# A change to a kernel

A Trainium2 kernel in raw Bass. Each change is traced through the code before it is run; then its result is given, and at the end why.

## The inputs

From the reference program:

~~~python
kernel_name = 'mk_adaln_d2_jaxref_r4_621a87'
~~~

The reference program's inputs, by name, type and shape:

~~~text
L0_attn_x: float32 [4, 1024, 256]
L0_attn_W_in: float32 [256, 1024]
L0_attn_conv_w: float32 [512, 4]
L0_attn_conv_b: float32 [512]
L0_attn_W_x: float32 [512, 33]
L0_attn_dt_w: float32 [512]
L0_attn_dt_b: float32 [512]
L0_attn_A_log: float32 [512, 16]
L0_attn_D: float32 [512]
L0_attn_W_out: float32 [512, 256]
L0_ffn_Wr: float32 [256, 8]
L0_ffn_W1: float32 [8, 256, 384]
L0_ffn_W2: float32 [8, 384, 256]
L0_ffn_W3: float32 [8, 256, 384]
L0_c: float32 [4, 256]
L0_wmod: float32 [256, 1536]
L1_attn_Wqkv: float32 [3072, 256]
L1_attn_Wo: float32 [256, 1024]
L1_ffn_gate_w: float32 [16, 256]
L1_ffn_w1: float32 [16, 256, 512]
L1_ffn_w2: float32 [16, 512, 256]
L1_c: float32 [4, 256]
L1_wmod: float32 [256, 1536]
~~~

## The kernel

This version passes the check below. Parts that the changes do not touch are left out, as marked.

~~~python
from contextlib import ExitStack
import numpy as np
import concourse.bass as bass
from concourse import mybir
ALU = mybir.AluOpType
ACT = mybir.ActivationFunctionType
F32 = mybir.dt.float32
U32, I32 = mybir.dt.uint32, mybir.dt.int32
AX_X = mybir.AxisListType.X
P = 128
B, T, E = 4, 1024, 256
TILES = B * T // P
TPB = T // P
KE = E // P
EPS_LN = 1e-5
DI, NS, DC = 512, 16, 4
MD = DI // P
CH = 512
CPB = T // CH
CT = CH // P
# ... lines 21 to 23 left out
RING_B = 2
EXPERTS0, H0 = 8, 384
# ... lines 26 to 37 stand in the diff
    pass
class Semaphores:
    def __init__(self, nc, prefix):
        self.nc, self.prefix, self.taken = nc, prefix, []
    def __enter__(self):
        return self
    def __call__(self, name):
        self.taken.append(self.nc.alloc_semaphore(self.prefix + name))
        return self.taken[-1]
    def __exit__(self, *failure):
        if not any(failure):
            self.nc.clear_and_free_semaphores(self.taken)
            self.nc.all_engine_barrier()
def link_on(eng, sem):
    count = [0]
    def link(ins):
        count[0] += 1
        ins.then_inc(sem, 1)
        eng.wait_ge(sem, count[0])
# ... lines 57 to 90 left out
def phase_mamba(nc, d, sh):
    with ExitStack() as ctx:
        sb = lambda name, shape: ctx.enter_context(nc.sbuf_tensor(name, shape, F32))
        ps = lambda name, shape: ctx.enter_context(nc.psum_tensor(name, shape, F32))
        sem = ctx.enter_context(Semaphores(nc, "ss_"))
        CHUNKS, HALVES, GH = B * CPB, MD // 2, NS // 2
        HS, GS = 2 * NS, 4
        GC = HALVES * GH
        OWN = (1, 5)
        PE_GROUPS = (0, 2, 3, 1, 4, 6, 5, 7)
        OTHER = tuple(g for g in range(GH) if g not in OWN)
        NO, NV = len(OWN), len(OTHER)
        RING_DA, RING_DBX, RING_H, RING_B, RING_C = 4, 3, 6, 2, 3
# ... lines 104 to 122 left out
        y_ps = [ps(f"y_ps{i}", [P, CH]) for i in range(2)]
# ... lines 124 to 129 left out
        mod_rows = own_h[0:6 * B].rearrange("p n m t -> p (n m t)")[:, 0:2 * E].rearrange("p (l e) -> p l e", l=2)
# ... lines 131 to 140 left out
        S = {n: sem(n) for n in names}
        b_loaded = [sem(f"b_loaded{i}") for i in range(RING_B)]
        c_loaded = [sem(f"c_loaded{i}") for i in range(RING_C)]
        x_in = [sem(f"x_in{i}") for i in range(6)]
        wmod_in, small_in, main_in, z_in = [sem("wmod_in0"), sem("wmod_in1")], sem("small_in"), sem("main_in"), sem("z_in")
        block = ctx.enter_context(nc.Block())
# ... lines 147 to 161 left out
        zeros_over = lambda tiles: sh.zeros[:].rearrange("p (o e) -> p o e", o=1).broadcast_to([P, tiles, E])
        @block.sync
        def _(sp):
# ... lines 165 to 174 left out
            def load_c(c, hf, g):
# ... lines 176 to 182 left out
                        sp.wait_ge(S["hc_ready"], hc_at(bc, bh * HS + bg * GS + GS - 1) + 1)
                if hf == 0 and g == 0:
# ... lines 185 to 194 stand in the diff
            xt = token_tiles(d["L0_attn_x"])
            w_in = d["L0_attn_W_in"].rearrange("(k p) f -> p k f", p=P)
            sp.dma_start(c_t[:], d["cT"]).then_inc(S["c_in"], 16)
            sp.dma_start(sh.x[:, 0:CT], xt[:, 0:CT]).then_inc(x_in[0], 16)
# ... lines 199 to 216 left out
            sp.dma_start(d["mod_rows"].rearrange("l j b e -> (j b) l e"), mod_rows).then_inc(S["mod_stored"], 16)
# ... lines 218 to 224 stand in the diff
                    hf, g = i // GH, i % GH
                    if i == GC - 2 and c + 1 < CHUNKS:
                        store_rows(c + 1)
                    if i + 1 < GC:
                        if c or i:
                            load_b(c, (i + 1) // GH, (i + 1) % GH)
                    elif c + 1 < CHUNKS:
# ... lines 232 to 242 stand in the diff
                pe.wait_ge(wmod_in[l], 16)
# ... lines 244 to 497 left out
                nc.scalar.copy(sh.x[:, tile:tile + 2, :], proj_ps[pair][:].rearrange("p (i e) -> p i e", i=2)).then_inc(S["out_added"], 1)
# ... lines 499 to 660 left out
                nc.vector.scalar_tensor_tensor(out=var, in0=var, scalar=1.0 / E, in1=dif, op0=ALU.mult, op1=ALU.add).then_inc(S["var_ready"], 1)
# ... lines 662 to 777 left out
def phase_route(nc, d, sh):
    NE = EXPERTS0
    RT = 4
    with ExitStack() as ctx:
        sb = lambda name, shape, dt=F32: ctx.enter_context(nc.sbuf_tensor(f"rt_{name}", shape, dt))
        ps = lambda name, shape: ctx.enter_context(nc.psum_tensor(f"rt_{name}", shape, F32))
        sem = ctx.enter_context(Semaphores(nc, "rt_"))
# ... lines 785 to 791 stand in the diff
        cand = sb("cand", [P, TILES, NE])
        rank = sb("rank", [P, TILES, NE])
        mask = sb("mask", [P, 2, TILES, NE])
        both = sb("both", [P, TILES, NE])
        iota_e = sb("iota_e", [P, TILES, NE])
        top = sb("top", [P, 2, TILES])
        idx = sb("idx", [P, TILES])
# ... lines 799 to 802 left out
        before = sb("before", [P, NE, TILES])
# ... lines 804 to 807 left out
        offs = sb("offs", [P, NE])
# ... lines 809 to 823 stand in the diff
        def _(sp):
            load_mods(sp, d, sh, 0, 1, mods_in)
            sp.dma_start(gate_w[:], d["L0_ffn_Wr"].rearrange("(k p) n -> p k n", p=P)).then_inc(gate_in, 16)
# ... lines 827 to 837 stand in the diff
            nc.gpsimd.memset(ones[:], 1.0).then_inc(pool_chain, 1)
            pool.wait_ge(pool_chain, 2)
            nc.gpsimd.affine_select(out=tri[:], in_=tri[:], compare_op=ALU.is_gt, fill=0.0, base=0, pattern=[[1, P]],
                                    channel_multiplier=-1).then_inc(consts_ready, 1)
            nc.gpsimd.iota(iota_e[:], pattern=[[0, TILES], [1, NE]], base=0, channel_multiplier=0,
                           allow_small_or_imprecise_dtypes=True).then_inc(consts_ready, 1)
            nc.gpsimd.memset(run_on[:], 1.0).then_inc(pool_chain, 1)
            pool.wait_ge(pool_chain, 3)
# ... lines 846 to 859 stand in the diff
            nc.scalar.activation(sh.var[:], sh.var[:], ACT.Sqrt).then_inc(std_ready, 1)
            with act.Fori(0, B) as b:
                for j in range(TPB):
                    act.wait_ge(row_turned, b * TPB + j + 1 + TPB)
                    act.wait_ge(logits_done, b * TPB + j + 1)
                    nc.scalar.copy(h_tr[:, j % RT], turned[j % RT][:]).then_inc(turn_copied, 1)
                act.wait_ge(logits_done, b * TPB + TPB + RT)
                nc.scalar.copy(logits[:, bass.ds(b * TPB, TPB), :], logit_ps[:]).then_inc(logits_copied, 1)
            act.wait_ge(logits_copied, B + 1)
            act.sem_inc(score_ready, 1)
            act.wait_ge(gap_ready, 1)
            nc.scalar.activation(sh.weight[:, 1], sh.weight[:, 1], ACT.Exp).then_inc(exp_ready, 1)
        @block.tensor
        def _(pe):
# ... lines 874 to 901 left out
            pe.wait_ge(masks_ready, 1)
# ... lines 903 to 908 stand in the diff
            finish_stats(nc, dve, link, sh, var_ready, std_ready)
            dve.wait_ge(mods_in, 16)
            def row_free(b, j):
                dve.wait_ge(row_turned, b * TPB + j + 1)
                if j % CT == 0:
                    dve.wait_ge(rows_copied[j // CT], b * 16 + 1)
# ... lines 915 to 933 stand in the diff
            link(nc.vector.tensor_tensor_scan(flat(before[:]), flat(run_on[:]), flat(total[:]), 0.0, ALU.mult, ALU.add))
            link(nc.vector.tensor_copy(count[:], before[:, :, TILES - 1]))
# ... lines 936 to 946 left out
            link(nc.vector.tensor_copy(sh.owner_i[:], owner[:]))
            link(nc.vector.tensor_tensor(cand[:], rank[:], offs[:].rearrange("p (o e) -> p o e", o=1).broadcast_to([P, TILES, NE]), ALU.add))
# ... lines 949 to 959 stand in the diff
        sb = lambda name, shape: ctx.enter_context(nc.sbuf_tensor(f"e0_{name}", shape, F32))
# ... lines 961 to 980 stand in the diff
        def tiles(eng, body):
            for r in range(U):
                body(r, r, 0)
            with eng.Fori(1, LOOPS - 1) as q:
                for r in range(U):
                    body(q * U + r, r, q)
            for r in range(U):
                body(TILES0 - U + r, r, LOOPS - 1)
        exists = lambda j: not isinstance(j, int) or 0 <= j < TILES0
        early = lambda j, n: isinstance(j, int) and j < n
# ... lines 991 to 1015 stand in the diff
                pe.wait_ge(x_in[r], q * 16 + 16)
                if not early(j, 1):
                    pe.wait_ge(x_copied, j)
# ... lines 1019 to 1046 left out
            def body(j, r, q):
                hidden(j, r)
                if exists(j - 1):
                    turn_p(j - 1, (r - 1) % U)
                if exists(j + 1):
                    turn_x(j + 1, (r + 1) % U, q + (r + 1) // U)
                if exists(j - 2):
                    output(j - 2, (r - 2) % U)
# ... lines 1055 to 1061 left out
        def _(act):
            def copy_x(j, r):
# ... lines 1064 to 1066 left out
                nc.scalar.copy(xt[:, r % 2], x_ps[:]).then_inc(x_copied, 1)
            def silu(j, r):
                act.wait_ge(h_done, j + 1)
# ... lines 1070 to 1092 stand in the diff
                dve.wait_ge(p_turned, j + 1)
                if not early(j, 2):
                    dve.wait_ge(y_done, j - 1)
                nc.vector.tensor_copy(pt[:, r % 2], p_ps[:]).then_inc(p_copied, 1)
            def multiply(j, r):
                dve.wait_ge(silu_done, j + 1)
# ... lines 1099 to 1110 stand in the diff
    with ExitStack() as ctx:
        sb = lambda name, shape: ctx.enter_context(nc.sbuf_tensor(f"e1_{name}", shape, F32))
        ps = lambda name, shape: ctx.enter_context(nc.psum_tensor(f"e1_{name}", shape, F32))
        sem = ctx.enter_context(Semaphores(nc, "e1_"))
        w1 = sb("w1", [P, 2, KE, F1])
        w2 = sb("w2", [P, 2, MF1, E])
        xs = sb("xs", [P, 2, S1, E])
        xt = sb("xt", [P, KE, CAP1])
        hid = sb("hid", [P, MF1, CAP1])
        ys = sb("ys", [P, 2, S1, E])
        x_ps = [ps(f"x_ps{i}", [P, KE, P]) for i in range(2)]
        h_ps = [ps(f"h_ps{i}", [P, HALF]) for i in range(4)]
        y_ps = [ps(f"y_ps{i}", [P, E]) for i in range(2)]
        w1_in, w2_in, x_in, y_out = ([sem(f"{n}{i}") for i in range(2)] for n in ("w1_in", "w2_in", "x_in", "y_out"))
        mods_in = sem("mods_in")
        x_turned, x_copied, h_done, h_act, y_done, y_copied = (sem(n) for n in "x_turned x_copied h_done h_act y_done y_copied".split())
        block = ctx.enter_context(nc.Block())
# ... lines 1128 to 1136 left out
        exists = lambda e: not isinstance(e, int) or e < EXPERTS1
        early = lambda e, n: isinstance(e, int) and e < n
# ... lines 1139 to 1141 left out
            def load(e, r, q):
                if not early(e, 2):
                    sp.wait_ge(x_turned, (e - 1) * S1)
                sp.dma_start(xs[:, r], d["slots1"][bass.ds(e * CAP1, CAP1), :].rearrange("(t p) f -> p t f", p=P)).then_inc(x_in[r], 16)
                if not early(e, 2):
                    sp.wait_ge(y_done, (e - 1) * S1)
                one = bass.ds(e, 1)
                sp.dma_start(w1[:, r], d["L1_ffn_w1"][one].rearrange("o (k p) f -> p (o k) f", p=P)).then_inc(w1_in[r], 16)
                sp.dma_start(w2[:, r], d["L1_ffn_w2"][one].rearrange("o (m p) f -> p (o m) f", p=P)).then_inc(w2_in[r], 16)
            def body(e, r, q):
                sp.wait_ge(y_copied, (e + 1) * S1)
                sp.dma_start(d["outs1"][bass.ds(e * CAP1, CAP1), :].rearrange("(t p) f -> p t f", p=P), ys[:, r]).then_inc(y_out[r], 16)
                if exists(e + 2):
                    load(e + 2, r, q + 1)
# ... lines 1156 to 1192 left out
            def body(e, r, q):
                hidden(e, r, q)
                for t in range(S1):
                    if exists(e + 1):
                        turn_x(e + 1, 1 - r, q + r, t)
                    output(e, r, q, t)
# ... lines 1199 to 1202 left out
        def _(act):
            def body(e, r, q):
                for n in range(NH):
                    m, part = n // 2, n % 2
                    act.wait_ge(h_done, e * NH + n + 1)
                    if n == 0 and not early(e, 1):
                        act.wait_ge(y_done, e * S1)
                    nc.scalar.activation(hid[:, m, part * HALF:(part + 1) * HALF], h_ps[n % 4][:], ACT.Gelu).then_inc(h_act, 1)
            experts(act, body)
# ... lines 1212 to 1218 left out
            def body(e, r, q):
                for t in range(S1):
                    if exists(e + 1):
                        copy_x(e + 1, 1 - r, t)
                    dve.wait_ge(y_done, e * S1 + t + 1)
                    if t == 0 and not early(e, 2):
                        dve.wait_ge(y_out[r], q * 16)
                    nc.vector.tensor_copy(ys[:, r, t, :], y_ps[(r + t) % 2][:]).then_inc(y_copied, 1)
# ... lines 1227 to 1230 left out
    R = 4
    with ExitStack() as ctx:
        sb = lambda name, shape: ctx.enter_context(nc.sbuf_tensor(f"cb_{name}", shape, F32))
        sem = ctx.enter_context(Semaphores(nc, "cb_"))
        y = sb("y", [P, R, 2, E])
        tmp = sb("tmp", [P, 2, E])
        gathered = [sem(f"gathered{r}") for r in range(R)]
        x_ready, chain = sem("x_ready"), sem("chain")
        out_stored = sem("out_stored")
        block = ctx.enter_context(nc.Block())
        @block.gpsimd
        def _(pool):
            for i in range(TILES):
                if i >= R:
                    pool.wait_ge(x_ready, i - R + 1)
                for k in range(2):
                    nc.gpsimd.indirect_dma_start(out=y[:, i % R, k, :], out_offset=None, in_=d["outs1"],
                                                 in_offset=bass.IndirectOffsetOnAxis(ap=sh.slot_of[:, k, i:i + 1], axis=0)
                                                 ).then_inc(gathered[i % R], 16)
        @block.vector
        def _(dve):
            with dve.Fori(0, B) as b:
                for j in range(TPB):
                    tile, r, t = b * TPB + j, j % R, tmp[:, j % 2, :]
                    dve.wait_ge(gathered[r], b * (32 * TPB // R) + 32 * (j // R + 1))
                    nc.vector.tensor_scalar(t, y[:, r, 0, :], sh.weight[:, 0, bass.ds(tile, 1)], None, ALU.mult).then_inc(chain, 1)
                    dve.wait_ge(chain, tile * 3 + 1)
                    nc.vector.scalar_tensor_tensor(out=t, in0=y[:, r, 1, :], scalar=sh.weight[:, 1, bass.ds(tile, 1)], in1=t,
                                                   op0=ALU.mult, op1=ALU.add).then_inc(chain, 1)
                    dve.wait_ge(chain, tile * 3 + 2)
                    nc.vector.tensor_tensor(t, t, sh.mods[:, 2, b, :], ALU.mult).then_inc(chain, 1)
                    dve.wait_ge(chain, tile * 3 + 3)
                    nc.vector.tensor_tensor(sh.x[:, tile, :], sh.x[:, tile, :], t, ALU.add).then_inc(x_ready, 1)
        @block.sync
        def _(sp):
            out = token_tiles(d["out"])
            parts = TILES // CT
            for i in range(parts):
                sp.wait_ge(x_ready, (i + 1) * CT)
                sp.dma_start(out[:, i * CT:(i + 1) * CT], sh.x[:, i * CT:(i + 1) * CT]).then_inc(out_stored, 16)
            sp.wait_ge(out_stored, 16 * parts)
def phase_attention(nc, d, sh):
    R = 2
# ... lines 1274 to 1276 left out
    PAIRS, NE = TPB // 2, EXPERTS1
    PIECES = 3 * CPB
    with ExitStack() as ctx:
        sb = lambda name, shape: ctx.enter_context(nc.sbuf_tensor(f"at_{name}", shape, F32))
        ps = lambda name, shape: ctx.enter_context(nc.psum_tensor(f"at_{name}", shape, F32))
        sem = ctx.enter_context(Semaphores(nc, "at_"))
# ... lines 1283 to 1291 stand in the diff
        v = sb("v", [P, 2, TPB, DH])
# ... lines 1293 to 1307 left out
        chances, cand, rank, both, iota_e, scores = (sb(n, [P, TPB, NE]) for n in "chances cand rank both iota_e scores".split())
        mask = sb("mask", [P, 2, TPB, NE])
        run_on, plus, before = (sb(n, [P, NE, TPB]) for n in "run_on plus before".split())
# ... lines 1311 to 1320 stand in the diff
        block = ctx.enter_context(nc.Block())
        ADD = tuple(1 + 3 * j for j in range(TPB))
# ... lines 1323 to 1327 left out
        def batches(eng, body):
            body(0, True, False)
            with eng.Fori(1, B - 1) as b:
                body(b, False, False)
# ... lines 1332 to 1354 stand in the diff
                                    pattern=[[-1, P]], channel_multiplier=1).then_inc(S["later_set"], 1)
# ... lines 1356 to 1367 left out
            def scatter(rb):
                pool.wait_ge(S["slots_ready"], rb + 1)
                for j in range(TPB):
                    i = rb * TPB + j
                    for k in range(2):
# ... lines 1373 to 1381 stand in the diff
                    pool.sem_inc(S["rows_left"], 1)
            scatter(B - 1)
            pool.wait_ge(S["scattered"], 2 * TILES * 16)
# ... lines 1385 to 1392 left out
            pe.sem_inc(S["row_turned"], 4)
# ... lines 1394 to 1420 left out
                nc.tensor.matmul(qk_ps[:, TPB * NE:2 * TPB * NE], ones[:], both[:], start=True, stop=True).then_inc(S["ranked"], 1)
# ... lines 1422 to 1576 left out
                chance(B - 1, pair)
# ... lines 1578 to 1595 stand in the diff
                stat = lambda i: sh.stats[:, at, i]
                mean, dif, var = sh.mean[:, at], sh.dif[:, at], sh.var[:, at]
                count = [0]
                def link(ins):
                    count[0] += 1
                    ins.then_inc(S[f"stats{which}_chain"], 1)
                    dve.wait_ge(S[f"stats{which}_chain"], nb * STATS_OPS + count[0])
# ... lines 1603 to 1621 left out
                dve.wait_ge(S["r_half_ready"], tile + 1)
# ... lines 1623 to 1647 left out
                    v.tensor_tensor(both[:], mask[:, 0], mask[:, 1], ALU.add).then_inc(S["masks_ready"], 1)
# ... lines 1649 to 1671 left out
                v.tensor_copy(sh.slot_of[:, :, bass.ds(rb * TPB, TPB)], slot[:]).then_inc(S["slots_ready"], 1)
# ... lines 1673 to 1681 left out
            def normalise_rows(nb, j):
# ... lines 1683 to 1685 left out
                dve.wait_ge(S["row_turned"], tile + 1)
                nc.vector.scalar_tensor_tensor(out=rows[:, j % 4, :], in0=sh.x[:, tile, :], scalar=sh.mean[:, bass.ds(tile, 1)],
                                               in1=sh.mods[:, 1, nb, :], op0=ALU.subtract, op1=ALU.mult).then_inc(S["half_ready"], 1)
# ... lines 1689 to 1699 stand in the diff
            dve.wait_ge(S["route_in"], 32)
            dve.wait_ge(S["consts_ready"], 9)
            dve.wait_ge(S["later_set"], 2)
            def batch(b, first_batch, last_batch):
# ... lines 1704 to 1736 left out
                for n in range(N + 4):
                    if n >= 4:
# ... lines 1739 to 1745 stand in the diff
                            invert(b + 1)
# ... lines 1747 to 1769 left out
                    nc.vector.tensor_tensor(gated[:, t % 2, :], bank(t)[:, 0:E], sh.mods[:, 2, b, :], ALU.mult).then_inc(S["out_added"], 1)
                    dve.wait_ge(S["out_added"], tile + 2)
                    nc.vector.tensor_tensor(sh.x[:, tile, :], sh.x[:, tile, :], gated[:, t % 2, :], ALU.add).then_inc(S["chain"], 1)
                    dve.wait_ge(S["chain"], tile + 1)
                    nc.vector.bn_stats(sh.stats[:, tile, :], sh.x[:, tile, :]).then_inc(S["stats2_in"], 1)
# ... lines 1775 to 1784 left out
def program(nc, d):
    sh = Shared()
    with ExitStack() as ctx:
        sb = lambda name, shape, dt=F32: ctx.enter_context(nc.sbuf_tensor(name, shape, dt))
        sh.x = sb("x", [P, TILES, E])
        sh.mods = sb("mods", [P, 3, B, E])
        sh.ident = sb("ident", [P, P])
        sh.stats = sb("stats", [P, TILES, 6])
# ... lines 1793 to 1799 stand in the diff
            sh.w_in = sl("w_in", [P, KE, 2 * DI])
            sh.w_out = sl("w_out", [P, MD, E])
            sh.w_x = sl("w_x", [P, MD, 1 + 2 * NS])
            sh.w_delta = sl("w_delta", [P, MD, P])
# ... lines 1804 to 1814 stand in the diff
            phase_route(nc, d, sh)
# ... lines 1816 to 1820 left out
          "L0_ffn_Wr", "L0_ffn_W1", "L0_ffn_W2", "L0_ffn_W3", "L1_ffn_w1", "L1_ffn_w2"]
# ... lines 1822 to 1829 stand in the diff
def lay_out(inputs):
# ... lines 1831 to 1848 left out
    for n, shape in _SCRATCH.items():
# ... lines 1850 to 1859 left out
~~~

## The check

Each version is built for the chip and then run in the instruction-level simulator with its race detector on. The run must end, and the outputs must be finite and agree with the reference within bounds. A version can fail by a data race, a semaphore race, a deadlock, NaN or inf, wrong values, a read of memory that it has not written, or a refusal by the build. The simulator fills memory that was never written with NaN and refuses most reads of bytes that still belong to an earlier tile.

## Change 1, to the kernel above

~~~diff
--- before.py
+++ after.py
@@ -26,12 +26,14 @@
 MH0 = H0 // P
 SLOTS0 = 2 * B * T + EXPERTS0 * P
 TILES0 = SLOTS0 // P
+META = 4
+ROW = E + META
 HEADS, DH = 8, 128
 EXPERTS1, F1 = 16, 512
 MF1 = F1 // P
 CAP1 = int(1.25 * B * T * 2 / EXPERTS1)
 SLOTS1 = EXPERTS1 * CAP1 + P
-FILL0, FILL1 = TILES0 // (B * CPB), EXPERTS1 * CAP1 // P // (B * CPB)
+FILL1 = EXPERTS1 * CAP1 // P // (B * CPB)
 def token_tiles(ap):
     return ap.rearrange("b (j p) e -> p (b j) e", p=P)
 class Shared:
@@ -185,10 +187,13 @@
                     sp.wait_ge(S["bc_stored"], c * 16 + 16)
                 sp.dma_start(c_all[:, at % RING_C], d["bc_rows"][c, NS + 2 * g:NS + 2 * g + 2].partition_broadcast(P)).then_inc(c_loaded[at % RING_C], 16)
             def fill(c, g):
-                rows, n, tiles = (d["slots0"], g, 3) if g < FILL0 // 3 else (d["slots1"], g - FILL0 // 3, 2)
-                first_row = c * ((FILL0 if g < FILL0 // 3 else FILL1) * P) + n * tiles * P
-                part = rows[first_row:first_row + tiles * P, :].rearrange("(a p) e -> p a e", p=P)
-                sp.dma_start(part, zeros_over(tiles)).then_inc(S["filled"], 16)
+                first_row = c * (FILL1 * P) + g * 2 * P
+                part = d["slots1"][first_row:first_row + 2 * P, :].rearrange("(a p) e -> p a e", p=P)
+                sp.dma_start(part, zeros_over(2)).then_inc(S["filled"], 16)
+            def store_x(c):
+                sp.wait_ge(S["out_added"], (c + 1) * 2)
+                rows = d["sums0"][c * CH:(c + 1) * CH, :].rearrange("(j p) e -> p j e", p=P)
+                sp.dma_start(rows, sh.x[:, c * CT:(c + 1) * CT]).then_inc(sh.x_stored, 16)
             def load_w(b):
                 sp.wait_ge(S["out_done"], b * CPB * 2)
                 sp.dma_start(sh.w_out[:], d["L0_attn_W_out"].rearrange("(k p) f -> p k f", p=P)).then_inc(S["w_loaded"], 16)
@@ -218,7 +223,7 @@
             sp.wait_ge(S["mod_stored"], 16)
             sp.dma_start(sh.mods[:, 2], d["mod_rows"][0, 2].partition_broadcast(P)).then_inc(S["g_in"], 16)
             sp.wait_ge(S["zeros_set"], 1)
-            for rows in (d["slots1"][FILL1 * P * CHUNKS:], d["outs1"][EXPERTS1 * CAP1:]):
+            for rows in (d["slots1"][FILL1 * P * CHUNKS:], d["outs1"][EXPERTS1 * CAP1:], d["sums0"][B * T:]):
                 sp.dma_start(rows.rearrange("(a p) e -> p a e", p=P), zeros_over(rows.shape[0] // P)).then_inc(S["filled"], 16)
             for c in range(CHUNKS):
                 for i in range(GC):
@@ -232,11 +237,14 @@
                         load_b(c + 1, 0, 0)
                     if c or i:
                         load_c(c, hf, g)
-                    if i % 2:
+                    if i % 2 and i // 2 < FILL1 // 2:
                         fill(c, i // 2)
+                    if c and i == GC - 3:
+                        store_x(c - 1)
                     if i == 5 and c and c % CPB == 0:
                         load_w(c // CPB)
-            sp.wait_ge(S["filled"], 16 * (GH * CHUNKS + 2))
+            sp.wait_ge(S["filled"], 16 * (FILL1 // 2 * CHUNKS + 3))
+            store_x(CHUNKS - 1)
         @block.tensor
         def _(pe):
             def mod_product(l):
@@ -785,7 +793,12 @@
         gate_w = sb("gate_w", [P, KE, NE])
         half = sb("half", [P, 4, E])
         row8 = sb("row8", [P, TPB, E])
-        h_rows = sb("h_rows", [P, TILES, E])
+        meta, token, spare = sb("meta", [P, TILES, META]), sb("token", [P, TILES]), sb("spare", [P, 1])
+        lane, block_at = sb("lane", [P, P]), sb("block_at", [P, TILES0])
+        hot_lane, hot_block = sb("hot_lane", [P, 2, 2, TPB, P]), sb("hot_block", [P, 2, 2, TPB, TILES0])
+        slot_i = sb("slot_i", [P, 2, TILES], I32)
+        lane_of, block_of = sb("lane_of", [P, 2, TILES]), sb("block_of", [P, 2, TILES])
+        held, empty = sb("held", [P, TILES0]), sb("empty", [P, TILES0])
         h_tr = sb("h_tr", [P, RT, KE, P])
         logits = sb("logits", [P, TILES, NE])
         scores = sb("scores", [P, TILES, NE])
@@ -809,15 +822,17 @@
         slot = sb("slot", [P, 2, TILES])
         wsum = sb("wsum", [P, TILES])
         tiles_at = sb("tiles_at", [P, TILES0])
-        owner = sb("owner", [P, TILES0])
+        owner = sh.owner
         turned = [ps(f"turned{i}", [P, KE, P]) for i in range(RT)]
         logit_ps = ps("logit_ps", [P, TPB, NE])
         tri_ps, tot_ps = ps("tri_ps", [P, TILES, NE]), ps("tot_ps", [P, TILES, NE])
+        held_ps = ps("held_ps", [P, TILES0])
         (mods_in, gate_in, var_ready, std_ready, chain, half_ready, row_ready, row_turned, turn_copied, logits_done,
-         logits_copied, consts_ready, score_ready, masks_ready, ranked, gap_ready, exp_ready, slots_ready, scattered, pool_chain) = (
+         logits_copied, consts_ready, score_ready, masks_ready, ranked, gap_ready, exp_ready, meta_ready, meta_stored, lane_hot, block_hot, held_done,
+         pool_chain) = (
             sem(n) for n in ("mods_in gate_in var_ready std_ready chain half_ready row_ready row_turned turn_copied logits_done "
                              "logits_copied consts_ready score_ready masks_ready ranked gap_ready exp_ready "
-                             "slots_ready scattered pool_chain").split())
+                             "meta_ready meta_stored lane_hot block_hot held_done pool_chain").split())
         rows_copied = [sem(f"rows_copied{th}") for th in range(CPB)]
         block = ctx.enter_context(nc.Block())
         @block.sync
@@ -827,11 +842,18 @@
             with sp.Fori(0, B) as b:
                 for th in range(CPB):
                     sp.wait_ge(row_ready, b * TPB + (th + 1) * CT + 4)
-                    sp.dma_start(h_rows[:, bass.ds(b * TPB + th * CT, CT), :], row8[:, th * CT:(th + 1) * CT, :]).then_inc(rows_copied[th], 16)
+                    rows = d["rows0"][bass.ds(b * T + th * CH, CH), 0:E].rearrange("(j p) e -> p j e", p=P)
+                    sp.dma_start(rows, row8[:, th * CT:(th + 1) * CT, :]).then_inc(rows_copied[th], 16)
             for e in range(EXPERTS0):
                 for i, name in enumerate(("L0_ffn_W1", "L0_ffn_W3")):
                     sp.dma_start(sh.w13[:, e, i], d[name][e].rearrange("(k p) f -> p k f", p=P)).then_inc(sh.e0_w_in, 16)
                 sp.dma_start(sh.w2_0[:, e], d["L0_ffn_W2"][e].rearrange("(m p) f -> p m f", p=P)).then_inc(sh.e0_w_in, 16)
+            sp.wait_ge(meta_ready, 1)
+            with nc.allow_non_contiguous_dma(reason="four numbers a row"):
+                sp.dma_start(d["rows0"][:, E:].rearrange("(t p) c -> p t c", p=P), meta[:]).then_inc(meta_stored, 16)
+            for th in range(CPB):
+                sp.wait_ge(rows_copied[th], 16 * B + 1)
+            sp.wait_ge(meta_stored, 16)
         @block.gpsimd
         def _(pool):
             nc.gpsimd.memset(tri[:], 1.0).then_inc(pool_chain, 1)
@@ -846,14 +868,14 @@
             nc.gpsimd.memset(run_on[:, :, 0:1], 0.0).then_inc(consts_ready, 1)
             nc.gpsimd.iota(tiles_at[:], pattern=[[P, TILES0]], base=0, channel_multiplier=0,
                            allow_small_or_imprecise_dtypes=True).then_inc(consts_ready, 1)
-            pool.wait_ge(slots_ready, 1)
-            for th in range(CPB):
-                pool.wait_ge(rows_copied[th], 16 * B + 1)
-            for i in range(TILES):
-                for k in range(2):
-                    nc.gpsimd.indirect_dma_start(out=d["slots0"], out_offset=bass.IndirectOffsetOnAxis(ap=sh.slot_of[:, k, i:i + 1], axis=0),
-                                                 in_=h_rows[:, i, :], in_offset=None).then_inc(scattered, 16)
-            pool.wait_ge(scattered, 2 * TILES * 16)
+            for dst, pattern, base, step in ((token, [[P, TILES]], 1, 1), (spare, [[0, 1]], B * T + 1, 1), (lane, [[1, P]], 0, 0),
+                                             (block_at, [[1, TILES0]], 0, 0)):
+                nc.gpsimd.iota(dst[:], pattern=pattern, base=base, channel_multiplier=step,
+                               allow_small_or_imprecise_dtypes=True).then_inc(consts_ready, 1)
+            of_token = lambda b: token[:, b * TPB:(b + 1) * TPB].rearrange("p (k t o) -> p k t o", k=1, o=1).broadcast_to([P, 2, TPB, TILES0])
+            for b in range(B):
+                pool.wait_ge(block_hot, 2 * b + 1)
+                nc.gpsimd.tensor_tensor(hot_block[:, b % 2], hot_block[:, b % 2], of_token(b), ALU.mult).then_inc(block_hot, 1)
         @block.scalar
         def _(act):
             act.wait_ge(var_ready, 1)
@@ -903,6 +925,14 @@
             pe.wait_ge(consts_ready, 1)
             nc.tensor.matmul(tri_ps[:], tri[:], both[:], start=True, stop=True).then_inc(ranked, 1)
             nc.tensor.matmul(tot_ps[:], ones[:], both[:], start=True, stop=True).then_inc(ranked, 1)
+            for b in range(B):
+                pe.wait_ge(lane_hot, b + 1)
+                pe.wait_ge(block_hot, 2 * b + 2)
+                for k in range(2):
+                    for j in range(TPB):
+                        last = nc.tensor.matmul(held_ps[:], hot_lane[:, b % 2, k, j, :], hot_block[:, b % 2, k, j, :],
+                                                start=(b == 0 and k == 0 and j == 0), stop=(b == B - 1 and k == 1 and j == TPB - 1))
+                last.then_inc(held_done, 1)
         @block.vector
         def _(dve):
             link = link_on(dve, chain)
@@ -915,19 +945,26 @@
             norm_rows(nc, dve, sh, half, row8, half_ready, row_ready, row_free)
             over = lambda a: a.rearrange("p (t o) -> p t o", o=1).broadcast_to([P, TILES, NE])
             dve.wait_ge(score_ready, 1)
-            dve.wait_ge(consts_ready, 4)
+            dve.wait_ge(consts_ready, 8)
             values = logits
             for k in range(2):
                 link(nc.vector.tensor_reduce(top[:, k], values[:], AX_X, ALU.max))
                 link(nc.vector.tensor_tensor(cand[:], values[:], over(top[:, k]), ALU.is_lt))
                 link(nc.vector.scalar_tensor_tensor(out=cand[:], in0=cand[:], scalar=float(NE), in1=iota_e[:], op0=ALU.mult, op1=ALU.add))
-                link(nc.vector.tensor_reduce(idx[:], cand[:], AX_X, ALU.min))
-                link(nc.vector.tensor_tensor(mask[:, k], iota_e[:], over(idx[:]), ALU.is_equal))
+                chosen = meta[:, :, 3] if k == 0 else idx[:]
+                link(nc.vector.tensor_reduce(chosen, cand[:], AX_X, ALU.min))
+                link(nc.vector.tensor_tensor(mask[:, k], iota_e[:], over(chosen), ALU.is_equal))
                 if k == 0:
                     link(nc.vector.scalar_tensor_tensor(out=scores[:], in0=mask[:, 0], scalar=-3e38, in1=values[:], op0=ALU.mult, op1=ALU.add))
                     values = scores
             nc.vector.tensor_tensor(both[:], mask[:, 0], mask[:, 1], ALU.add).then_inc(masks_ready, 1)
             nc.vector.tensor_tensor(sh.weight[:, 1], top[:, 1], top[:, 0], ALU.subtract).then_inc(gap_ready, 1)
+            link(nc.vector.tensor_copy(meta[:, :, 0], token[:]))
+            dve.wait_ge(exp_ready, 1)
+            link(nc.vector.tensor_scalar(wsum[:], sh.weight[:, 1], 1.0, None, ALU.add))
+            link(nc.vector.reciprocal(sh.weight[:, 0], wsum[:]))
+            link(nc.vector.tensor_tensor(meta[:, :, 2], sh.weight[:, 1], sh.weight[:, 0], ALU.mult))
+            nc.vector.tensor_tensor(meta[:, :, 1], sh.weight[:, 0], meta[:, :, 2], ALU.subtract).then_inc(meta_ready, 1)
             dve.wait_ge(ranked, 2)
             link(nc.vector.tensor_copy(total[:], tot_ps[:].rearrange("p t e -> p e t")))
             flat = lambda a: a.rearrange("p e t -> p (e t)")
@@ -949,11 +986,25 @@
             for k in range(2):
                 link(nc.vector.tensor_tensor(scores[:], mask[:, k], cand[:], ALU.mult))
                 link(nc.vector.tensor_reduce(slot[:, k], scores[:], AX_X, ALU.add))
-            nc.vector.tensor_copy(sh.slot_of[:], slot[:]).then_inc(slots_ready, 1)
-            dve.wait_ge(exp_ready, 1)
-            link(nc.vector.tensor_scalar(wsum[:], sh.weight[:, 1], 1.0, None, ALU.add))
-            link(nc.vector.reciprocal(sh.weight[:, 0], wsum[:]))
-            link(nc.vector.tensor_tensor(sh.weight[:, 1], sh.weight[:, 1], sh.weight[:, 0], ALU.mult))
+            link(nc.vector.tensor_copy(slot_i[:], slot[:]))
+            link(nc.vector.tensor_scalar(slot_i[:], slot_i[:], 7, None, ALU.arith_shift_right))
+            link(nc.vector.tensor_copy(block_of[:], slot_i[:]))
+            link(nc.vector.scalar_tensor_tensor(out=lane_of[:], in0=block_of[:], scalar=float(-P), in1=slot[:], op0=ALU.mult, op1=ALU.add))
+            wide = lambda a, b, n: a[:, :, b * TPB:(b + 1) * TPB].rearrange("p k (t o) -> p k t o", o=1).broadcast_to([P, 2, TPB, n])
+            every = lambda a, n: a[:].rearrange("p (k t o) -> p k t o", k=1, t=1).broadcast_to([P, 2, TPB, n])
+            for b in range(B):
+                if b >= 2:
+                    dve.wait_ge(held_done, b - 1)
+                nc.vector.tensor_tensor(hot_block[:, b % 2], wide(block_of, b, TILES0), every(block_at, TILES0), ALU.is_equal).then_inc(block_hot, 1)
+                nc.vector.tensor_tensor(hot_lane[:, b % 2], wide(lane_of, b, P), every(lane, P), ALU.is_equal).then_inc(lane_hot, 1)
+            dve.wait_ge(held_done, B)
+            link(nc.vector.tensor_scalar(sh.gather_i[:], held_ps[:], -1.0, 0.0, ALU.add, ALU.max))
+            link(nc.vector.tensor_copy(held[:], held_ps[:]))
+            link(nc.vector.tensor_scalar(empty[:], held[:], 0.0, None, ALU.is_equal))
+            link(nc.vector.scalar_tensor_tensor(out=empty[:], in0=empty[:], scalar=spare[:, 0:1], in1=held[:], op0=ALU.mult, op1=ALU.add))
+            link(nc.vector.tensor_scalar(sh.add_i[:], empty[:], -1.0, None, ALU.add))
+            for b in range(1, B):
+                link(nc.vector.tensor_scalar(sh.later[:, b - 1], held[:], float(b * T), None, ALU.is_gt))
 def phase_experts0(nc, d, sh):
     U = 4
     with ExitStack() as ctx:
@@ -961,20 +1012,20 @@
         ps = lambda name, shape: ctx.enter_context(nc.psum_tensor(f"e0_{name}", shape, F32))
         sem = ctx.enter_context(Semaphores(nc, "e0_"))
         w13, w2 = sh.w13, sh.w2_0
-        xs = sb("xs", [P, U, E])
+        xs = sb("xs", [P, U, ROW])
         xt = sb("xt", [P, 2, KE, P])
         act_h = sb("act_h", [P, 2, H0])
         prod = sb("prod", [P, 2, H0])
         pt = sb("pt", [P, 2, MH0, P])
-        ys = sb("ys", [P, U, E])
+        ys, gate_row, weight = sb("ys", [P, U, E]), sb("gate_row", [P, U, E]), sb("weight", [P, U])
         x_ps = ps("x_ps", [P, KE, P])
         h_ps = [ps(f"h_ps{i}", [P, H0]) for i in range(2)]
         g_ps = [ps(f"g_ps{i}", [P, H0]) for i in range(2)]
         p_ps = ps("p_ps", [P, MH0, P])
         y_ps = ps("y_ps", [P, E])
-        x_in, y_out = [sem(f"x_in{i}") for i in range(U)], [sem(f"y_out{i}") for i in range(U)]
-        x_turned, x_copied, h_done, silu_done, prod_done, p_turned, p_copied, y_done, y_copied = (
-            sem(n) for n in "x_turned x_copied h_done silu_done prod_done p_turned p_copied y_done y_copied".split())
+        x_in = [sem(f"x_in{i}") for i in range(U)]
+        x_turned, x_copied, h_done, silu_done, prod_done, p_turned, p_copied, y_done, y_copied, steps_set, weight_chain, gate_chain, added = (
+            sem(n) for n in "x_turned x_copied h_done silu_done prod_done p_turned p_copied y_done y_copied steps_set weight_chain gate_chain added".split())
         block = ctx.enter_context(nc.Block())
         LOOPS = TILES0 // U
         assert TILES0 % U == 0
@@ -991,25 +1042,30 @@
         @block.sync
         def _(sp):
             sp.dma_start(sh.w_qkv[:], d["wqkvT"].rearrange("(k p) (h c f) -> p k h c f", p=P, h=HEADS, c=3)).then_inc(sh.att_w_in, 16)
-            def load(j, r):
-                if not early(j, U):
-                    sp.wait_ge(x_turned, j - U + 1)
-                sp.dma_start(xs[:, r], d["slots0"][bass.ds(j * P, P), :]).then_inc(x_in[r], 16)
-            def store(j, r):
-                sp.wait_ge(y_copied, j + 1)
-                sp.dma_start(d["outs0"][bass.ds(j * P, P), :], ys[:, r]).then_inc(y_out[r], 16)
-            def body(j, r, q):
-                if exists(j + 2):
-                    load(j + 2, (r + 2) % U)
-                if exists(j - 2):
-                    store(j - 2, (r - 2) % U)
-            load(0, 0)
-            load(1, 1)
-            tiles(sp, body)
-            store(TILES0 - 2, U - 2)
-            store(TILES0 - 1, U - 1)
-            for r in range(U):
-                sp.wait_ge(y_out[r], 16 * LOOPS + 1)
+        @block.gpsimd
+        def _(pool):
+            def gather(j):
+                if j >= U:
+                    pool.wait_ge(x_turned, j - U + 1)
+                    pool.wait_ge(weight_chain, 2 * (j - U + 1))
+                nc.gpsimd.indirect_dma_start(out=xs[:, j % U, :], out_offset=None, in_=d["rows0"],
+                                             in_offset=bass.IndirectOffsetOnAxis(ap=sh.gather_i[:, j:j + 1], axis=0)).then_inc(x_in[j % U], 16)
+            def add(j):
+                pool.wait_ge(y_copied, j + 1)
+                if j:
+                    pool.wait_ge(added, j * 16)
+                nc.gpsimd.indirect_dma_start(out=d["sums0"], out_offset=bass.IndirectOffsetOnAxis(ap=sh.add_i[:, j:j + 1], axis=0),
+                                             in_=ys[:, j % U, :], in_offset=None, compute_op=ALU.add).then_inc(added, 16)
+            AHEAD, BEHIND = 3, 3
+            for j in range(AHEAD):
+                gather(j)
+            pool.wait_ge(sh.x_stored, 16 * B * CPB)
+            for j in range(TILES0 + BEHIND):
+                if j + AHEAD < TILES0:
+                    gather(j + AHEAD)
+                if j >= BEHIND:
+                    add(j - BEHIND)
+            pool.wait_ge(added, TILES0 * 16)
         @block.tensor
         def _(pe):
             def turn_x(j, r, q):
@@ -1070,23 +1126,12 @@
                 if not early(j, 2):
                     act.wait_ge(prod_done, j - 1)
                 nc.scalar.activation(act_h[:, r % 2], h_ps[r % 2][:], ACT.Silu).then_inc(silu_done, 1)
-            def copy_y(j, r, q):
-                act.wait_ge(y_done, j + 1)
-                if not early(j, U):
-                    act.wait_ge(y_out[r], q * 16 + 1)
-                nc.scalar.copy(ys[:, r], y_ps[:]).then_inc(y_copied, 1)
             def body(j, r, q):
                 silu(j, r)
                 if exists(j + 1):
                     copy_x(j + 1, (r + 1) % U)
-                if exists(j - 2):
-                    copy_y(j - 2, (r - 2) % U, q - (1 if r < 2 else 0))
-            for r in range(U):
-                act.sem_inc(y_out[r], 1)
             copy_x(0, 0)
             tiles(act, body)
-            copy_y(TILES0 - 2, U - 2, LOOPS - 1)
-            copy_y(TILES0 - 1, U - 1, LOOPS - 1)
         @block.vector
         def _(dve):
             def copy_p(j, r):
@@ -1099,12 +1144,45 @@
                 if not early(j, 2):
                     dve.wait_ge(p_turned, j - 1)
                 nc.vector.tensor_tensor(prod[:, r % 2], act_h[:, r % 2], g_ps[r % 2][:], ALU.mult).then_inc(prod_done, 1)
+            def read_weight(j, r, q):
+                dve.wait_ge(x_in[r], q * 16 + 16)
+                if not early(j, U):
+                    dve.wait_ge(y_copied, j - U + 1)
+                at = weight[:, r:r + 1]
+                nc.vector.scalar_tensor_tensor(out=at, in0=xs[:, r, E + 3:E + 4], scalar=sh.owner[:, bass.ds(j, 1)], in1=xs[:, r, E + 1:E + 2],
+                                               op0=ALU.is_equal, op1=ALU.mult).then_inc(weight_chain, 1)
+                dve.wait_ge(weight_chain, j * 2 + 1)
+                nc.vector.tensor_tensor(at, at, xs[:, r, E + 2:E + 3], ALU.add).then_inc(weight_chain, 1)
+            def gate_rows(j, r):
+                for b in range(1, B):
+                    before = sh.mods[:, 2, 0, :] if b == 1 else gate_row[:, r, :]
+                    if b > 1:
+                        dve.wait_ge(gate_chain, j * (B - 1) + b - 1)
+                    nc.vector.scalar_tensor_tensor(out=gate_row[:, r, :], in0=sh.mods[:, 1, b, :], scalar=sh.later[:, b - 1, bass.ds(j, 1)], in1=before,
+                                                   op0=ALU.mult, op1=ALU.add).then_inc(gate_chain, 1)
+            def scale_y(j, r):
+                dve.wait_ge(y_done, j + 1)
+                dve.wait_ge(gate_chain, (j + 1) * (B - 1))
+                dve.wait_ge(weight_chain, (j + 1) * 2)
+                if not early(j, U):
+                    dve.wait_ge(added, (j - U + 1) * 16)
+                nc.vector.scalar_tensor_tensor(out=ys[:, r], in0=y_ps[:], scalar=weight[:, r:r + 1], in1=gate_row[:, r, :],
+                                               op0=ALU.mult, op1=ALU.mult).then_inc(y_copied, 1)
             def body(j, r, q):
                 if exists(j - 1):
                     copy_p(j - 1, (r - 1) % U)
                 multiply(j, r)
+                read_weight(j, r, q)
+                gate_rows(j, r)
+                if exists(j - 2):
+                    scale_y(j - 2, (r - 2) % U)
+            for b in range(1, B):
+                nc.vector.tensor_tensor(sh.mods[:, 1, b, :], sh.mods[:, 2, b, :], sh.mods[:, 2, b - 1, :], ALU.subtract).then_inc(steps_set, 1)
+            dve.wait_ge(steps_set, B - 1)
             tiles(dve, body)
             copy_p(TILES0 - 1, U - 1)
+            scale_y(TILES0 - 2, U - 2)
+            scale_y(TILES0 - 1, U - 1)
 def phase_experts1(nc, d, sh):
     S1 = CAP1 // P
     HALF = CAP1 // 2
@@ -1283,9 +1361,6 @@
         w_qkv = sh.w_qkv
         w_o = sb("w_o", [P, HEADS, E])
         pos = sb("pos", [P, T])
-        gate0 = sb("gate0", [P, B, E])
-        y = sb("y", [P, R, 2, E])
-        tmp = sb("tmp", [P, 2, E])
         rows = sb("rows", [P, 4, E])
         hidden_pos = sb("later", [P, P])
         h_b = sb("h_b", [P, CPB, KE, CH])
@@ -1311,10 +1386,10 @@
         so_far, offs, spare = sb("so_far", [P, NE]), sb("offs", [P, NE]), sb("spare", [P, 1])
         top, slot, valid = (sb(n, [P, 2, TPB]) for n in "top slot valid".split())
         idx, wsum = sb("idx", [P, TPB]), sb("wsum", [P, TPB])
-        gathered = [sem(f"gathered{r}") for r in range(R)]
-        names = ("route_in stats2_in stats2_chain var2_ready std2_ready rstd2_ready r_half_ready r_row_ready r_turned_done "
+        x_first = [sem(f"x_first{th}") for th in range(CPB)]
+        names = ("x_in route_in stats2_in stats2_chain var2_ready std2_ready rstd2_ready r_half_ready r_row_ready r_turned_done "
                  "r_turn_copied logits_done chances_ready pick_chain masks_ready ranked rank_taken consts_ready slots_ready scattered rows_left "
-                 "mods_in pos_in w_o_in combine_chain combined stats_in stats_chain var_ready std_ready rstd_ready half_ready row_ready row_turned "
+                 "mods_in pos_in w_o_in stats_in stats_chain var_ready std_ready rstd_ready half_ready row_ready row_turned "
                  "h_copied later_set qk_done qk_ready scored masked max_taken bias_ready exp_done inverted "
                  "normed turned0 turned1 copied0 copied1 pv_done attn_ready out_done out_added chain").split()
         S = {n: sem(n) for n in names}
@@ -1332,23 +1407,20 @@
             body(B - 1, False, True)
         @block.sync
         def _(sp):
+            for th in range(CPB):
+                at = slice(th * CT, (th + 1) * CT)
+                sp.dma_start(sh.x[:, at], d["sums0"][th * CH:(th + 1) * CH, :].rearrange("(j p) e -> p j e", p=P)).then_inc(x_first[th], 16)
             load_mods(sp, d, sh, 1, 0, S["mods_in"])
-            sp.dma_start(gate0[:], d["mod_rows"][0, 5].partition_broadcast(P)).then_inc(S["mods_in"], 16)
             sp.dma_start(mods2[:], d["mod_rows"][1, 3:5].partition_broadcast(P)).then_inc(S["route_in"], 16)
             sp.dma_start(gate_w[:], d["gate_wT"].rearrange("(k p) n -> p k n", p=P)).then_inc(S["route_in"], 16)
             sp.dma_start(pos[:], d["posT"]).then_inc(S["pos_in"], 16)
             sp.dma_start(w_o[:], d["woT"].rearrange("(h p) e -> p h e", p=P)).then_inc(S["w_o_in"], 16)
+            for b in range(1, B):
+                rows_in = d["sums0"][b * T:(b + 1) * T, :].rearrange("(j p) e -> p j e", p=P)
+                sp.dma_start(sh.x[:, b * TPB:(b + 1) * TPB], rows_in).then_inc(S["x_in"], 16)
+                sp.wait_ge(S["x_in"], b * 16)
         @block.gpsimd
         def _(pool):
-            def fetch(i):
-                if i >= R:
-                    pool.wait_ge(S["combined"], i - R + 1)
-                for k in range(2):
-                    nc.gpsimd.indirect_dma_start(out=y[:, i % R, k, :], out_offset=None, in_=d["outs0"],
-                                                 in_offset=bass.IndirectOffsetOnAxis(ap=sh.slot_of[:, k, i:i + 1], axis=0)
-                                                 ).then_inc(gathered[i % R], 16)
-            for i in range(TPB):
-                fetch(i)
             nc.gpsimd.memset(hidden_pos[:], 0.0).then_inc(S["later_set"], 1)
             pool.wait_ge(S["later_set"], 1)
             nc.gpsimd.affine_select(out=hidden_pos[:], in_=hidden_pos[:], compare_op=ALU.is_ge, fill=-3e38, base=0,
@@ -1373,9 +1445,6 @@
                         nc.gpsimd.indirect_dma_start(out=d["slots1"], out_offset=bass.IndirectOffsetOnAxis(ap=sh.slot_of[:, k, i:i + 1], axis=0),
                                                      in_=r_rows[:, j, :], in_offset=None).then_inc(S["scattered"], 16)
             for b in range(B):
-                if b + 1 < B:
-                    for j in range(TPB):
-                        fetch((b + 1) * TPB + j)
                 if b > 0:
                     scatter(b - 1)
                     pool.wait_ge(S["scattered"], b * 2 * TPB * 16)
@@ -1578,18 +1647,12 @@
         @block.vector
         def _(dve):
             STATS_OPS = 6
-            def combine(nb, j):
-                tile, r, t = nb * TPB + j, j % R, tmp[:, j % 2, :]
-                dve.wait_ge(gathered[r], nb * (32 * TPB // R) + 32 * (j // R + 1))
-                nc.vector.tensor_scalar(t, y[:, r, 0, :], sh.weight[:, 0, bass.ds(tile, 1)], None, ALU.mult).then_inc(S["combine_chain"], 1)
-                dve.wait_ge(S["combine_chain"], tile * 3 + 1)
-                nc.vector.scalar_tensor_tensor(out=t, in0=y[:, r, 1, :], scalar=sh.weight[:, 1, bass.ds(tile, 1)], in1=t,
-                                               op0=ALU.mult, op1=ALU.add).then_inc(S["combine_chain"], 1)
-                dve.wait_ge(S["combine_chain"], tile * 3 + 2)
-                nc.vector.tensor_tensor(t, t, gate0[:, nb, :], ALU.mult).then_inc(S["combine_chain"], 1)
-                dve.wait_ge(S["combine_chain"], tile * 3 + 3)
-                nc.vector.tensor_tensor(sh.x[:, tile, :], sh.x[:, tile, :], t, ALU.add).then_inc(S["combined"], 1)
-                dve.wait_ge(S["combined"], tile + 1)
+            def stats(nb, j):
+                tile = nb * TPB + j
+                if isinstance(nb, int) and nb == 0:
+                    dve.wait_ge(x_first[j // CT], 16)
+                else:
+                    dve.wait_ge(S["x_in"], nb * 16)
                 nc.vector.bn_stats(sh.stats[:, tile, :], sh.x[:, tile, :]).then_inc(S["stats_in"], 1)
             def variance(nb, which=""):
                 at = bass.ds(nb * TPB, TPB)
@@ -1689,11 +1752,11 @@
                 dve.wait_ge(S["half_ready"], tile + 1)
                 nc.vector.scalar_tensor_tensor(out=rows[:, j % 4, :], in0=rows[:, j % 4, :], scalar=sh.rstd[:, bass.ds(tile, 1)],
                                                in1=sh.mods[:, 0, nb, :], op0=ALU.mult, op1=ALU.add).then_inc(S["row_ready"], 1)
-            dve.wait_ge(S["mods_in"], 32)
             for j in range(TPB):
-                combine(0, j)
+                stats(0, j)
             variance(0)
             invert(0)
+            dve.wait_ge(S["mods_in"], 16)
             for j in range(TPB):
                 normalise_rows(0, j)
             dve.wait_ge(S["pos_in"], 16)
@@ -1739,7 +1802,7 @@
                         keep(n - 4)
                     if not last_batch:
                         if n in ADD:
-                            combine(b + 1, ADD.index(n))
+                            stats(b + 1, ADD.index(n))
                         if n == VAR:
                             variance(b + 1)
                         if n == INVERT:
@@ -1793,7 +1856,6 @@
         sh.mean, sh.var, sh.rstd, sh.dif = (sb(name, [P, TILES]) for name in ("mean", "var", "rstd", "dif"))
         sh.slot_of = sb("slot_of", [P, 2, TILES], U32)
         sh.weight = sb("weight", [P, 2, TILES])
-        sh.owner_i = sb("owner_i", [P, TILES0], I32)
         with ExitStack() as first_block:
             sl = lambda name, shape: first_block.enter_context(nc.sbuf_tensor(name, shape, F32))
             sh.zeros = sl("zeros", [P, E])
@@ -1804,11 +1866,15 @@
             sh.conv_w = sl("conv_w", [P, MD, DC])
             sh.vecs = sl("inner_vecs", [P, 4, MD])
             sh.a_neg = sl("a_neg", [P, MD, NS])
+            sh.x_stored = ctx.enter_context(Semaphores(nc, "xo_"))("stored")
             phase_mamba(nc, d, sh)
         sh.w_qkv = sb("w_qkv", [P, KE, HEADS, 3, DH])
         sh.att_w_in = ctx.enter_context(Semaphores(nc, "aw_"))("loaded")
         with ExitStack() as second_block:
-            sw = lambda name, shape: second_block.enter_context(nc.sbuf_tensor(name, shape, F32))
+            sw = lambda name, shape, dt=F32: second_block.enter_context(nc.sbuf_tensor(name, shape, dt))
+            sh.owner_i, sh.owner = sw("owner_i", [P, TILES0], I32), sw("owner", [P, TILES0])
+            sh.gather_i, sh.add_i = sw("gather_i", [P, TILES0], U32), sw("add_i", [P, TILES0], U32)
+            sh.later = sw("later", [P, B - 1, TILES0])
             sh.w13 = sw("w13", [P, EXPERTS0, 2, KE, H0])
             sh.w2_0 = sw("w2_0", [P, EXPERTS0, MH0, E])
             sh.e0_w_in = second_block.enter_context(Semaphores(nc, "ew_"))("loaded")
@@ -1822,8 +1888,8 @@
 _SCRATCH = {
     "mod_rows": [2, 6, B, E],
     "bc_rows": [B * CPB, 2 * NS, CH],
-    "slots0": [SLOTS0, E],
-    "outs0": [SLOTS0, E],
+    "rows0": [B * T, ROW],
+    "sums0": [B * T + P, E],
     "slots1": [SLOTS1, E],
     "outs1": [SLOTS1, E],
 }
~~~

### Trace

1. Hunks in order.
- Constants: META 4, ROW 260; FILL0 goes, FILL1 stays.
- Mamba sync: `fill` covers slots1 only; `store_x` copies sh.x to sums0 on sh.x_stored; the sums0 tail is zeroed.
- Route tensors: h_rows goes; meta, token, spare, lane, block_at, hot_lane, hot_block, slot_i, lane_of, block_of, held, empty arrive, plus PSUM held_ps and semaphores meta_ready, meta_stored, lane_hot, block_hot, held_done.
- Route queues: sync stores rows0; Pool adds four iotas and a multiply per batch; PE adds the held_ps product; DVE builds meta, one-hots, gather_i, add_i, later.
- Experts0: Pool gathers rows0 and accumulates into sums0; DVE scales y; ACT loses copy_y.
- Attention: combine goes, sh.x is reloaded from sums0.
- Program: owner_i, owner, gather_i, add_i, later go into second_block; scratch slots0 and outs0 are replaced by rows0 and sums0.

2. Do the fill counts agree? CAP1 = int(1.25*4096*2/16) = 640; 16*640/128 = 80 tiles over 8 chunks gives FILL1 = 10. GC = 16, so odd i gives i//2 = 0..7, and `i // 2 < FILL1 // 2` keeps five. Five per chunk times 8 plus three tails is 43, and `16 * (FILL1 // 2 * CHUNKS + 3)` is 16*43. Closed.

3. Is sh.x final when stored? `sp.wait_ge(S["out_added"], (c + 1) * 2)` counts the ScalarE copies of two tiles each into sh.x, two per chunk of CT = 4 tiles. The consumer is `pool.wait_ge(sh.x_stored, 16 * B * CPB)`, 128 for eight stores, so only the full total is awaited. The ACT lines that place the last out_added are left out; the counts printed fit.

4. Route space and PSUM. h_rows frees 32 KiB per partition; hot_lane takes 2*2*8*128*4 = 16 KiB and hot_block 2*2*8*72*4 = 9 KiB, the rest small. TILES0 = 9216/128 = 72, so held_ps is 288 bytes. With four turned tiles, logit_ps, tri_ps, tot_ps and held_ps there are eight PSUM tensors for eight banks, each below 2 KiB. That fits.

5. Meta bytes: column 3 is written by the first min reduce (`chosen = meta[:, :, 3]`), 0 by the token copy, 2 by the linked multiply, 1 by the last op, which increments meta_ready. All four precede `sp.wait_ge(meta_ready, 1)`. The token iota is covered by `consts_ready, 8`: four earlier increments and four new ones, all from Pool. exp_ready is now awaited earlier, but gap_ready is raised just above it, so ACT can answer.

6. The one-hot loop. DVE, per b:
`nc.vector.tensor_tensor(hot_block[:, b % 2], ...).then_inc(block_hot, 1)`, then hot_lane with `.then_inc(lane_hot, 1)`; the only guard is `if b >= 2: dve.wait_ge(held_done, b - 1)`.
Pool, per b: `pool.wait_ge(block_hot, 2 * b + 1)`, then the in-place multiply by the token number, `.then_inc(block_hot, 1)`.
PE, per b: `pe.wait_ge(lane_hot, b + 1)` and `pe.wait_ge(block_hot, 2 * b + 2)`.
The intended order of block_hot is DVE0, Pool0, DVE1, Pool1. Question: what keeps DVE1 behind Pool0?

7. Run by hand. b = 0: DVE0 raises block_hot to 1, lane_hot goes to 1. Pool passes its wait at 1 and starts on hot_block[:, 0], 2*8*72 = 1152 elements per partition. b = 1 on DVE: no wait, since b < 2; it writes the other half, hot_block[:, 1], and raises block_hot. If Pool0 is unfinished, block_hot is now 2 from DVE0 and DVE1. PE's wait for b = 0 is exactly 2, with lane_hot already 1. It can therefore pass while Pool still multiplies hot_block[:, 0].

8. Does any other line order these? Pool0 and DVE1 touch different halves, so no memory dependency with a wait lies between them. The Trainium skill's overview says the engines have their own instruction streams and synchronise only through semaphores. PE's sole tie to Pool's product is block_hot. Nothing closes the question: the value 2 can be met by Pool0's increment or DVE1's.

9. Later trips. b = 1: PE wants 4. After held_done 1, DVE2 may raise the count, so DVE0, DVE1, DVE2 and Pool0 make 4 without Pool1. The fault recurs. Relative speed does not cure it: even if Pool0 normally ends first, behind hot_lane's 2048 elements on DVE, the two increments remain unordered. A mispassed wait would have matmuls take unmultiplied ones or partly multiplied data, hence also a data race on hot_block as a consequence.

10. Remaining route: held_ps has one accumulation group, start at the first of 64 matmuls, stop at the last. `dve.wait_ge(held_done, B)` precedes its reads, and held_done comes from PE only. Empty slots: held = 0 gives gather 0 by the max and add_i = 4097 + p - 1 = 4096 + p, inside the sums0 tail of 128 rows. Values are sound.

11. Experts0 counts. Gather j waits x_turned j-3 and weight_chain 2(j-3), so xs ring 4 is free and x_in[r] has one DMA in flight. Pool at iteration j gathers j+3, which needs x_turned j, then adds j-3, which needs y_copied j-2. DVE's scale_y(j) waits added (j-3)*16, behind what Pool has reached, so there is no cycle. Accumulates are serial through `pool.wait_ge(added, j * 16)`, which meets the DMA page's warning that accumulating DMAs on the same bytes must wait for the earlier semaphore. added is raised by one DMA at a time.

12. Gate: mods[:, 1, b] becomes a difference after route is done; `steps_set, B - 1` guards it. later is held > b*T with held = token + 1, right at batch edges. load_mods is left out, so its gate slot is not checked. Attention reloads sh.x with x_first per half and x_in serialised by `sp.wait_ge(S["x_in"], b * 16)`; each count has one source.

13. Weighing. The fault found open is block_hot, fed by DVE and Pool with PE and Pool waiting on intermediate values; DVE's second increment is not ordered behind Pool's first. A detector working on order sees a wait that different increments can satisfy on any timing; an actual overlap of PE and Pool on hot_block and wrong token numbers follow from it only on some schedules. The forecast is a semaphore race in the route phase.

Verdict before the run: it fails with a semaphore race (chance of passing: 7 in 100).

### Result

The version failed with a semaphore race.

~~~text
SemaphoreRace: PE (I-8519) waits for semaphore $123 rt_block_hot >= 2, which can be met by DVE (I-8880) (incremented it to 2) and also by Pool (I-8323) (incremented it to 3): on hardware the wait may pass after either.
~~~

## Why change 1 failed

Another version passed the same check. Against the failing version (the hunks that bear on the fault; 2 others are left out):

~~~diff
--- before.py
+++ after.py
@@ -828,11 +828,11 @@
         tri_ps, tot_ps = ps("tri_ps", [P, TILES, NE]), ps("tot_ps", [P, TILES, NE])
         held_ps = ps("held_ps", [P, TILES0])
         (mods_in, gate_in, var_ready, std_ready, chain, half_ready, row_ready, row_turned, turn_copied, logits_done,
-         logits_copied, consts_ready, score_ready, masks_ready, ranked, gap_ready, exp_ready, meta_ready, meta_stored, lane_hot, block_hot, held_done,
+         logits_copied, consts_ready, score_ready, masks_ready, ranked, gap_ready, exp_ready, meta_ready, meta_stored, lane_hot, block_hot, block_set, held_done,
          pool_chain) = (
             sem(n) for n in ("mods_in gate_in var_ready std_ready chain half_ready row_ready row_turned turn_copied logits_done "
                              "logits_copied consts_ready score_ready masks_ready ranked gap_ready exp_ready "
-                             "meta_ready meta_stored lane_hot block_hot held_done pool_chain").split())
+                             "meta_ready meta_stored lane_hot block_hot block_set held_done pool_chain").split())
         rows_copied = [sem(f"rows_copied{th}") for th in range(CPB)]
         block = ctx.enter_context(nc.Block())
         @block.sync
@@ -874,8 +874,8 @@
                                allow_small_or_imprecise_dtypes=True).then_inc(consts_ready, 1)
             of_token = lambda b: token[:, b * TPB:(b + 1) * TPB].rearrange("p (k t o) -> p k t o", k=1, o=1).broadcast_to([P, 2, TPB, TILES0])
             for b in range(B):
-                pool.wait_ge(block_hot, 2 * b + 1)
-                nc.gpsimd.tensor_tensor(hot_block[:, b % 2], hot_block[:, b % 2], of_token(b), ALU.mult).then_inc(block_hot, 1)
+                pool.wait_ge(block_hot, b + 1)
+                nc.gpsimd.tensor_tensor(hot_block[:, b % 2], hot_block[:, b % 2], of_token(b), ALU.mult).then_inc(block_set, 1)
         @block.scalar
         def _(act):
             act.wait_ge(var_ready, 1)
@@ -927,7 +927,7 @@
             nc.tensor.matmul(tot_ps[:], ones[:], both[:], start=True, stop=True).then_inc(ranked, 1)
             for b in range(B):
                 pe.wait_ge(lane_hot, b + 1)
-                pe.wait_ge(block_hot, 2 * b + 2)
+                pe.wait_ge(block_set, b + 1)
                 for k in range(2):
                     for j in range(TPB):
                         last = nc.tensor.matmul(held_ps[:], hot_lane[:, b % 2, k, j, :], hot_block[:, b % 2, k, j, :],
~~~

`block_hot` has two writers, and nothing orders DVE's second increment against Pool's first. DVE raises it after each `hot_block[:, b % 2]`, with no guard before `if b >= 2`; Pool raises it after its in-place multiply by `of_token(b)`. PE waits `2 * b + 2`, meant to count DVE0 and Pool0.

DVE0 makes 1 and Pool starts on half 0. DVE's b = 1 write goes to half 1 without waiting and makes 2. The message shows this order: DVE incremented to 2, Pool to 3. Either increment can satisfy PE's first wait. The rule, that a wait must not be satisfiable by different unordered increments, is the message's; the absence of ordering is in the code.

The repair adds `block_set`, raised by Pool alone. PE waits `pe.wait_ge(block_set, b + 1)`, Pool waits `pool.wait_ge(block_hot, b + 1)`, and each semaphore has one writer. PE now starts only after Pool's product, so this is a cure. DVE's rewrite of half 0 remains behind `held_done`.

A chip would be harmed too: the Trainium skill's architecture page says engines run in parallel and synchronise only through semaphores. PE could read `hot_block` half 0 while Pool multiplies it and form wrong token numbers (not run).

The trace in hindsight. The forecast was right, and by the real cause: step 7 found that DVE0 and DVE1 alone reach 2, and step 8 that no line orders DVE1 behind Pool0. The message confirms both.

Step 9's second case, 4 from DVE0, DVE1, DVE2 and Pool0, recounts correctly but is not run. Its `hot_block` data race is a consequence and is absent from the passing version.

Step 11 leaves a place unchecked: at q = 1, r = 0 the symbolic `scale_y(j - 2)` skips `early`, and `(j - U + 1) * 16` with tile 2 is -16. This result does not test it.

Step 3 rests partly on left-out `out_added` lines, step 12 on the left-out `load_mods`.

To carry over. When two engines increment one semaphore in turn, check whether the first can increment again before the second's increment arrives, above all where double buffering lets the first engine run a trip ahead unguarded.
